# A change to a kernel

A Trainium2 kernel in Tile for eight cores. Each change is traced through the code before it is run; then its result is given, and at the end why.

## The inputs

From the reference program:

~~~python
kernel_name = 'mk_macaron_d1_jaxref_r4_05bff1'
~~~

The reference program's inputs, by name, type and shape, before any split over the cores:

~~~text
L0_attn_x: bfloat16 [2, 2048, 256]
L0_attn_Wp: bfloat16 [256, 40]
L0_attn_bp: bfloat16 [40]
L0_attn_Wv: bfloat16 [256, 256]
L0_attn_Wo: bfloat16 [256, 256]
L0_ffn_attn_nw: bfloat16 [256]
L0_ffn_attn_nb: bfloat16 [256]
L0_ffn_wg: bfloat16 [256, 8]
L0_ffn_inter_w: bfloat16 [8, 256, 1024]
L0_ffn_inter_b: bfloat16 [8, 1024]
L0_ffn_output_w: bfloat16 [8, 1024, 256]
L0_ffn_output_b: bfloat16 [8, 256]
L0_ffn_res_inter_w: bfloat16 [256, 1024]
L0_ffn_res_inter_b: bfloat16 [1024]
L0_ffn_res_output_w: bfloat16 [1024, 256]
L0_ffn_res_output_b: bfloat16 [256]
L0_ffn_res_coef: bfloat16 [256, 2]
~~~

## The kernel

This version passes the check below. Parts that the changes do not touch are left out, as marked.

~~~python
import concourse.bass as bass
import concourse.tile as tile
from concourse import mybir
from concourse.replica_groups import get_cc_xor_peer_info
F32 = mybir.dt.float32
F16 = mybir.dt.float16
BF16 = mybir.dt.bfloat16
I32 = mybir.dt.int32
U32 = mybir.dt.uint32
ALU = mybir.AluOpType
ACT = mybir.ActivationFunctionType
AX = mybir.AxisListType
GROUPS = [list(range(8))]
CORES = ("core_a", "core_b", "hbm")
def input_shard_spec():
    return {
        "L0_attn_x": (None, CORES, None),
        "L0_ffn_inter_w": (CORES, None, None),
        "L0_ffn_inter_b": (CORES, None),
        "L0_ffn_output_w": (CORES, None, None),
        "L0_ffn_output_b": (CORES, None),
    }
class Kernel:
    def __init__(self, tc, ins, outs):
        self.tc, self.nc, self.ins, self.out = tc, tc.nc, ins, outs[0]
    def constants(self, cp):
# ... lines 27 to 30 left out
        self.xbf = cp.tile([128, 4, 256], BF16, name="xbf")
        self.wgc = cp.tile([128, 2, 10], BF16, name="wgc_bf")
        self.colb = cp.tile([128, 20], BF16, name="colb")
        def column(lo, n, name, eng):
            src = ins[name][:] if len(ins[name].shape) == 1 else ins[name][0, :]
            eng.dma_start(out=self.colb[:, lo:lo + n], in_=src.rearrange("(k p) -> p k", p=128))
        nc.sync.dma_start(out=self.xbf[:, 0:2, :], in_=xv[0])
# ... lines 38 to 43 left out
        def load(name, shape, src, late=False):
            t = cp.tile(shape, BF16, name=name)
            if late:
                late_loads.append((t, src))
            else:
                nc.sync.dma_start(out=t[:], in_=src)
            return t
        def load_late(lo, hi):
            for t, src in late_loads[lo:hi]:
                first = t[0:1, 0:1] if len(t.shape) == 2 else t[0:1, 0, 0:1]
                nc.gpsimd.memset(first, 0.0)
                nc.sync.dma_start(out=t[:], in_=src)
        self.load_late = load_late
        column(12, 8, "L0_ffn_res_inter_b", nc.sync)
        self.rw1 = load("rw1", [128, 2, 1024], ins["L0_ffn_res_inter_w"].rearrange("(k p) n -> p k n", p=128))
        column(4, 8, "L0_ffn_inter_b", nc.sync)
        self.ew1 = load("ew1", [128, 2, 1024], ins["L0_ffn_inter_w"].rearrange("o (k p) n -> p (o k) n", p=128), late=True)
        self.ew2 = load("ew2", [128, 8, 256], ins["L0_ffn_output_w"].rearrange("o (k p) n -> p (o k) n", p=128), late=True)
        self.eb2 = load("eb2", [128, 256], ins["L0_ffn_output_b"][0, :].partition_broadcast(128), late=True)
        self.wv = load("wv", [128, 2, 256], ins["L0_attn_Wv"].rearrange("(k p) n -> p k n", p=128), late=True)
        self.wp = load("wp", [128, 2, 40], ins["L0_attn_Wp"].rearrange("(k p) n -> p k n", p=128), late=True)
        self.bp = load("bp", [128, 40], ins["L0_attn_bp"][:].partition_broadcast(128), late=True)
        self.rw2 = load("rw2", [128, 8, 256], ins["L0_ffn_res_output_w"].rearrange("(k p) n -> p k n", p=128), late=True)
        self.rb2 = load("rb2", [128, 256], ins["L0_ffn_res_output_b"][:].partition_broadcast(128), late=True)
        self.wo = load("wo", [128, 2, 256], ins["L0_attn_Wo"].rearrange("(k p) n -> p k n", p=128), late=True)
        ones = cp.tile([128, 128], F32, name="ones")
        nc.gpsimd.memset(ones[:], 1.0)
        def tile(name, shape, dt=F32, fill=None):
            t = cp.tile(shape, dt, name=name)
            if fill is not None:
                nc.gpsimd.memset(t[:], fill)
            return t
        def select(name, dt, op):
            t = tile(name, [128, 128], dt)
            nc.gpsimd.affine_select(out=t[:], in_=ones[:], compare_op=op, fill=0.0, base=0, pattern=[[1, 128]], channel_multiplier=-1)
            return t
        def ramp(ap, step, n, base=0, mult=0):
            nc.gpsimd.iota(ap, pattern=[[step, n]], base=base, channel_multiplier=mult, allow_small_or_imprecise_dtypes=True)
        self.fill = cp.tile([128, 512], BF16, name="fill")
        nc.vector.memset(self.fill[:], 0.5)
        self.idb = select("idb", BF16, ALU.is_equal)
        self.half = tile("half", [128, 4], fill=-0.5)
        self.epsr = tile("epsr", [128, 2], fill=1e-5)
        nc.gpsimd.memset(self.epsr[:, 1:2], 1e-17)
        self.onesb = tile("onesb", [1, 128], BF16, fill=1.0)
        self.ones256b = tile("ones256b", [128, 128], BF16, fill=1.0 / 256.0)
        onesh = tile("onesh", [128, 128], F16, fill=1.0)
        self.rev8 = tile("rev8", [128, 8])
        ramp(self.rev8[:], -1, 8, base=8)
        self.id16 = select("id16", F16, ALU.is_equal)
        self.zero = tile("zero", [32, 128], fill=0.0)
        self.io16 = tile("io16", [32, 512], F16)
        self.g1 = tile("g1", [64, 512], F16)
        self.g3 = tile("g3", [32, 512], F16)
        self.row = tile("row", [64, 130], F16)
        self.nrow = tile("nrow", [32, 130], F16)
        self.cols = tile("cols", [128, 20])
# ... lines 101 to 115 left out
        def setup_gate(ps):
            def step0():
                nc.gpsimd.tensor_copy(bcol[:], self.colb[:, 2:4].unsqueeze(2).to_broadcast([128, 2, 128]))
            def step1():
                nc.vector.tensor_tensor(out=gw[:], in0=self.wgc[:], in1=self.colb[:, 0:2].unsqueeze(2).to_broadcast([128, 2, 10]), op=ALU.mult)
            def step2():
                nc.vector.tensor_copy(self.g0h[:], gw[:])
            def step3():
                nc.vector.tensor_tensor(out=self.g0l[:], in0=gw[:], in1=self.g0h[:], op=ALU.subtract)
            def step4():
                self.pm = ps.tile([128, 2, 10], F32, name="pm", tag="po", bufs=2)
                for t, g in enumerate((self.g0h, self.g0l)):
                    for k in range(2):
                        nc.tensor.matmul(self.pm[:, 0, :], lhsT=onesh[:], rhs=g[:, k, :], start=t == 0 and k == 0, stop=t == 1 and k == 1)
                for k in range(2):
                    nc.tensor.matmul(self.pm[:, 1, :], lhsT=bcol[:, k, :], rhs=self.wgc[:, k, :], start=k == 0, stop=k == 1)
            def step5():
                nc.vector.tensor_copy(self.cols[:, 0:4], self.colb[:, 0:4])
                nc.vector.tensor_copy(self.csum[:], self.pm[:, 0, :])
                nc.vector.tensor_copy(self.bw[:], self.pm[:, 1, :])
            return step0, step1, step2, step3, step4, step5
        def centre_gate():
            nc.vector.scalar_tensor_tensor(out=gc[:], in0=self.csum[:].unsqueeze(1).to_broadcast([128, 2, 10]), scalar=-1.0 / 256.0, in1=gw[:],
                                           op0=ALU.mult, op1=ALU.add)
            nc.vector.tensor_copy(self.gh[:], gc[:])
            nc.vector.tensor_tensor(out=self.gl[:], in0=gc[:], in1=self.gh[:], op=ALU.subtract)
        self.centre_gate = centre_gate
        self.setup_gate = setup_gate
        def constants_route():
            self.id32 = select("id32", F32, ALU.is_equal)
            ramp(self.io16[:], 1, 512)
            ramp(self.g1[32:33, :], 1, 512)
        self.constants_route = constants_route
        def constants_late():
            self.upper = select("upper", F32, ALU.is_gt)
            self.upperi = select("upperi", F32, ALU.is_ge)
            nc.gpsimd.memset(self.row[32:33, :], 0.0)
            nc.gpsimd.memset(self.row[32:33, 128:129], 1.0)
            ramp(self.row[0:32, 129:130], 0, 1, mult=128)
            ramp(self.nrow[:, 129:130], 0, 1, mult=-128)
            ramp(io32[:], 1, 32)
            ramp(jcol[:], 0, 1, mult=1)
            self.ones16 = tile("ones16", [128, 1], F16, fill=1.0)
            self.upper16 = select("upper16", F16, ALU.is_gt)
        self.constants_late = constants_late
        def constants_attention():
            self.causal = select("causal", F16, ALU.is_ge)
            for d in range(5):
                nc.gpsimd.memset(wf[:, :, (1 << d):(2 << d)], sum(2.0 ** -k for k in range(d + 1, 6)) / 5.0)
            nc.gpsimd.memset(wf[:, :, 0:1], 0.0)
            for b in range(2):
                nc.gpsimd.memset(self.snd[b][:, :, :, 32:33], 1.0)
            nc.gpsimd.memset(self.kf[:, :, 0:1], 1.0)
            nc.gpsimd.memset(self.kt[:], 0.0)
            nc.gpsimd.memset(self.qt[:], 0.0)
        self.constants_attention = constants_attention
        def setup_routing():
            nc.vector.tensor_copy(self.cols[:, 4:20], self.colb[:, 4:20])
            nc.vector.tensor_copy(self.myrev[:], self.rev8[:, bass.ds(pid, 1)])
        self.setup_routing = setup_routing
        def setup_blocks():
            mp4 = tile("mp4", [32, 4])
            for b in range(2):
                nc.vector.tensor_scalar(out=mp4[:, 2 * b:2 * b + 2], in0=io32[:, bass.ds(pid * 2 + 16 * b, 2)], scalar1=jcol[:], scalar2=None, op0=ALU.is_gt)
            nc.vector.tensor_copy(self.mpre[:], mp4[:].unsqueeze(2).to_broadcast([32, 4, 128]))
        self.setup_blocks = setup_blocks
        def setup_wcol(ps):
            pw = ps.tile([128, 128], F16, name="pw", tag="sm")
            nc.tensor.transpose(pw[:], wf[:].rearrange("p a f -> p (a f)"), self.id16[:])
            nc.vector.tensor_copy(self.wcol[:], pw[:, 0:1])
        self.setup_wcol = setup_wcol
    def stat_tiles(self, sp):
        self.st = sp.tile([128, 4, 6], F32, name="st")
        self.mv = sp.tile([128, 4, 2], F32, name="mv")
        self.sq = sp.tile([128, 2, 4], F32, name="sq")
        self.rs = sp.tile([128, 2, 4], F32, name="rs")
        self.nms = sp.tile([128, 4], F32, name="nms")
        self.dum = sp.tile([128, 2], F32, name="dum")
    def bn(self, xt, i):
        self.nc.vector.bn_stats(out=self.st[:, i, :], in_=xt[:, i, :])
    def ag(self, i):
        self.nc.vector.bn_aggr(out=self.mv[:, i, :], in_=self.st[:, i, :])
    def eps(self, lo, hi, e):
        nc = self.nc
        nc.vector.tensor_scalar(out=self.sq[:, e, lo:hi], in0=self.mv[:, lo:hi, 1], scalar1=self.epsr[:, e:e + 1], scalar2=None, op0=ALU.add)
    def pow(self, lo, hi, e):
        self.nc.gpsimd.tensor_tensor(out=self.rs[:, e, lo:hi], in0=self.sq[:, e, lo:hi], in1=self.half[:, lo:hi], op=ALU.pow)
    def neg_mean(self, lo, hi, e):
        self.nc.vector.scalar_tensor_tensor(out=self.nms[:, lo:hi], in0=self.mv[:, lo:hi, 0], scalar=-1.0, in1=self.rs[:, e, lo:hi],
                                            op0=ALU.mult, op1=ALU.mult)
    def spin(self, n, cols=512):
        spun = self.pool.tile([128, 512], F32, name="spun", tag="ph", bufs=3)
        for _ in range(n):
            self.nc.tensor.matmul(spun[:, 0:cols], lhsT=self.fill[:, 0:128], rhs=self.fill[:, 0:cols], start=True, stop=True)
    def load_table(self, func):
        self.nc.scalar.activation(out=self.dum[:, 1:2], in_=self.dum[:, 0:1], func=func)
    def normed(self, z16, xt, i, e):
        self.nc.scalar.activation(out=z16[:, i, :], in_=xt[:, i, :], func=ACT.Identity, scale=self.rs[:, e, i:i + 1], bias=self.nms[:, i:i + 1])
    def send_z(self, cc, n, z16, i):
        zv = self.zall[n][:, :].rearrange("(b r i p) c -> b i p r c", b=2, r=8, p=128)
        return cc.remote_dma_broadcast_einops(zv[i // 2, i % 2], z16[:, i, :], remote_sem=self.sems[3 * n], repeat="R p c -> S p R c", exact_deps=True)
    def route(self, sp, cc, n, lg, lo, hi):
        nc = self.nc
        if lo == 0:
            self.lgs = sp.tile([128, 4, 10], F32, name="lgs")
            self.mx = sp.tile([128, 4, 2], F32, name="mx")
            self.oh = sp.tile([128, 4, 8], F32, name="oh")
            self.vme = sp.tile([128, 4], F32, name="vme")
# ... lines 224 to 227 left out
        if n == 0:
            nc.vector.tensor_tensor(out=lgs, in0=lg[:], in1=rs_all, op=ALU.mult)
        else:
            nc.vector.tensor_tensor(out=lgs, in0=lg[:], in1=self.lx[:, t, :], op=ALU.add)
            nc.vector.tensor_tensor(out=lgs, in0=lgs, in1=rs_all, op=ALU.mult)
        shift = self.gt[:] if n == 0 else self.bw[:].unsqueeze(1).to_broadcast([128, T, 10])
        nc.vector.tensor_tensor(out=lgs, in0=lgs, in1=shift, op=ALU.add)
        nc.vector.tensor_reduce(out=self.mx[:, t, 0], in_=lgs[:, :, 0:8], axis=AX.X, op=ALU.max)
# ... lines 236 to 241 left out
    def front(self, sp, pp, cc, xt):
        nc = self.nc
        z16 = sp.tile([128, 4, 256], F16, name="z16")
        xp = pp.tile([128, 2, 512], BF16, name="xp", tag="tr", bufs=2)
# ... lines 246 to 248 left out
        xs = sp.tile([128, 2, 512], BF16, name="xs")
        def half(h):
            nc.scalar.activation(out=xs[:, :, h * 256:(h + 1) * 256], in_=xp[:, :, h * 256:(h + 1) * 256], func=ACT.Copy)
        gate = self.setup_gate(pp)
        bn, ag = self.bn, self.ag
        eps, nm, pw = lambda lo, hi: self.eps(lo, hi, 1), lambda lo, hi: self.neg_mean(lo, hi, 1), lambda lo, hi: self.pow(lo, hi, 1)
        bn(xt, 0)
        ag(0)
# ... lines 257 to 280 left out
        lg = pp.tile([128, 4, 10], F32, name="lg", tag="sm")
# ... lines 282 to 291 left out
        self.gt = sp.tile([128, 4, 10], F32, name="gt")
# ... lines 293 to 297 left out
    def ffn(self, sp, pp, cc, n, xt, z16, lg, finish):
# ... lines 299 to 301 left out
        mv, rs, nms, cols = self.mv, self.rs, self.nms, self.cols
        self.route(sp, cc, n, lg, 0 if n == 0 else 2, 4)
        lgs, mx, vme = self.lgs, self.mx, self.vme
        rev = self.rev8[:].unsqueeze(1).to_broadcast([128, 4, 8])
# ... lines 306 to 312 left out
        zt = [pp.tile([128, 512], F16, name="zt", tag="tr", bufs=2) for _ in range(2)]
        for i in range(4):
            for k in range(2):
                nc.tensor.transpose(zt[k][:, i * 128:(i + 1) * 128], z16[:, i, k * 128:(k + 1) * 128], self.id16[:])
            if n == 1 and i < 3:
                self.spin(1)
        at16 = sp.tile([128, 2, 512], F16, name="at16")
        def affine(dst, src, k, eng):
            if eng is nc.scalar:
                nc.scalar.activation(out=dst, in_=src, func=ACT.Identity, scale=cols[:, k:k + 1], bias=cols[:, 2 + k:3 + k])
            else:
                nc.vector.tensor_scalar(out=dst, in0=src, scalar1=cols[:, k:k + 1], scalar2=cols[:, 2 + k:3 + k], op0=ALU.mult, op1=ALU.add)
        self.spin(3 if n == 0 else 4)
        affine(at16[:, 0, :], zt[0][:], 0, nc.scalar)
        affine(at16[:, 1, :], zt[1][:], 1, nc.vector)
# ... lines 328 to 331 left out
        hr = sp.tile([128, 8, 512], F16, name="hid")
        def res1(m):
            ph = pp.tile([128, 512], F32, name="ph", bufs=3)
            for k in range(2):
                nc.tensor.matmul(ph[:], lhsT=self.rw1[:, k, m * 128:(m + 1) * 128], rhs=at16[:, k, :], start=k == 0, stop=k == 1)
            nc.scalar.activation(out=hr[:, m, :], in_=ph[:], func=ACT.Gelu_apprx_tanh, bias=cols[:, 12 + m:13 + m])
        pos = []
        def res2(h):
            pos.append(pp.tile([128, 2, 256], F32, name="pr", tag="tr", bufs=2))
            for u in range(2):
                for k in range(8):
                    i = 2 * h + u
                    nc.tensor.matmul(pos[h][:, u, :], lhsT=hr[:, k, i * 128:(i + 1) * 128], rhs=self.rw2[:, k, :], start=k == 0, stop=k == 7)
        vflat = vall[:].rearrange("p b r i -> p (b r i)")
        vt = pp.tile([32, 128], F32, name="vt", tag="sm")
        nc.tensor.transpose(vt[:], vflat, self.id32[:])
        mt = sp.tile([32, 128], F32, name="mt")
        nc.vector.tensor_scalar(out=mt[:], in0=vt[:], scalar1=self.myrev[0:32, :], scalar2=None, op0=ALU.is_equal)
        cum = sp.tile([32, 128], F32, name="cum")
# ... lines 351 to 354 left out
        pb = pp.tile([32, 2], F32, name="pb", tag="sm")
        nc.tensor.matmul(pb[:, 0:1], lhsT=self.upper[0:32, 0:32], rhs=cum[:, 127:128], start=True, stop=True)
        nc.tensor.matmul(pb[:, 1:2], lhsT=self.upperi[0:32, 0:32], rhs=cum[:, 127:128], start=True, stop=True)
        res1(1)
        row, nrow, g1, g3 = self.row, self.nrow, self.g1, self.g3
        nc.gpsimd.tensor_scalar(out=nrow[:, 0:128], in0=cum[:], scalar1=-1.0, scalar2=0.0, op0=ALU.mult, op1=ALU.add)
        nc.vector.tensor_copy(row[0:32, 0:128], cum[:])
        nc.vector.tensor_scalar(out=g1[0:32, :], in0=self.io16[:], scalar1=pb[:, 0:1], scalar2=None, op0=ALU.is_ge)
        nc.vector.tensor_scalar(out=row[0:32, 128:129], in0=pb[:, 0:1], scalar1=-1.0, scalar2=None, op0=ALU.mult)
        nc.vector.tensor_copy(nrow[:, 128:129], pb[:, 0:1])
        nc.vector.tensor_scalar(out=g3[:], in0=self.io16[:], scalar1=pb[:, 1:2], scalar2=None, op0=ALU.is_ge)
        ct = sp.tile([128, 4], F32, name="ct")
        tok = sp.tile([128, 4], U32, name="tok")
        junk = sp.tile([128, 128], F16, name="junk")
        xe = sp.tile([128, 4, 256], F16, name="xe")
        sels = []
        for c in range(4):
            sel = pp.tile([128, 130], F32, name="sel", tag="tr" if c < 2 else "po", bufs=2)
            nc.tensor.matmul(sel[:], lhsT=g1[0:33, c * 128:(c + 1) * 128], rhs=row[0:33, :], start=True, stop=False)
            nc.tensor.matmul(sel[:], lhsT=g3[:, c * 128:(c + 1) * 128], rhs=nrow[:], start=False, stop=True)
            sels.append(sel)
            if c == 1:
# ... lines 377 to 382 left out
        for c in range(4):
            nc.gpsimd.indirect_dma_start(out=xe[:, c, :], out_offset=None, in_=zall[:, :],
                                         in_offset=bass.IndirectOffsetOnAxis(ap=tok[:, c:c + 1], axis=0))
        if n == 0:
            self.load_late(3, 99)
        oha = sp.tile([128, 8, 32], F16, name="oha")
        nc.vector.tensor_tensor(out=oha[:], in0=vflat.unsqueeze(1).to_broadcast([128, 8, 32]),
                                in1=self.rev8[:].unsqueeze(2).to_broadcast([128, 8, 32]), op=ALU.is_equal)
        oho = sp.tile([128, 4, 8], F16, name="oho")
# ... lines 392 to 400 left out
        pc = pp.tile([32, 8], F32, name="pc", tag="sm")
        for e in range(8):
            nc.tensor.matmul(pc[:, e:e + 1], lhsT=oha[:, e, :], rhs=self.ones16[:], start=True, stop=True)
        cnt = sp.tile([32, 8], F16, name="cnt")
        nc.vector.tensor_copy(cnt[:], pc[:])
# ... lines 406 to 408 left out
        ae = sp.tile([128, 2, 512], F16, name="ae")
        he = sp.tile([128, 8, 512], F16, name="hide")
        ye = sp.tile([128, 4, 256], F16, name="ye")
        def load_part(h):
            t0, T = parts[h]
            for k in range(2):
                xt_ = pp.tile([128, 256], F16, name="xet", tag="tr", bufs=2)
                for u in range(T):
                    nc.tensor.transpose(xt_[:, u * 128:(u + 1) * 128], xe[:, t0 + u, k * 128:(k + 1) * 128], self.id16[:])
                affine(ae[:, k, t0 * 128:(t0 + T) * 128], xt_[:, 0:T * 128], k, nc.scalar if k == 0 and h == 0 else nc.vector)
        def first(h, m):
            t0, T = parts[h]
            t = slice(t0 * 128, (t0 + T) * 128)
            ph = pp.tile([128, 256], F32, name="pf", tag="ph", bufs=3)
            for k in range(2):
                nc.tensor.matmul(ph[:, 0:T * 128], lhsT=self.ew1[:, k, m * 128:(m + 1) * 128], rhs=ae[:, k, t], start=k == 0, stop=k == 1)
            nc.scalar.activation(out=he[:, m, t], in_=ph[:, 0:T * 128], func=ACT.Gelu_apprx_tanh, bias=cols[:, 4 + m:5 + m])
        yv = yall[:, :].rearrange("(r i p) c -> i p r c", i=4, p=128)
        inc_y = 0
        def send_y(h):
            t0, T = parts[h]
            inc = 0
            for u in range(T):
                c = t0 + u
                nc.vector.tensor_tensor(out=ye[:, c, :], in0=pse[h][:, u, :], in1=self.eb2[:], op=ALU.add)
                inc += cc.remote_dma_broadcast_einops(yv[c], ye[:, c, :], remote_sem=s_y, repeat="R p c -> S p R c", exact_deps=True)
            return inc
        pse = {}
        def seconds(h, k):
            t0, T = parts[h]
            if k == 0:
                pse[h] = pp.tile([128, 2, 256], F32, name="po", bufs=2)
            for u in range(T):
                c = t0 + u
                nc.tensor.matmul(pse[h][:, u, :], lhsT=he[:, k, c * 128:(c + 1) * 128], rhs=self.ew2[:, k, :],
                                 start=k == 0 and u == 0, stop=k == 7, skip_group_check=True)
        pl = pp.tile([128, 4, 8], F32, name="pl", tag="sm")
        def places(lo, hi):
            for i in range(lo, hi):
                nc.tensor.matmul(pl[:, i, :], lhsT=self.upper16[:], rhs=oho[:, i, :], start=True, stop=False)
                nc.tensor.matmul(pl[:, i, :], lhsT=self.mpre[:, i, :], rhs=cnt[:], start=False, stop=True)
        load_part(0)
        places(0, 2)
# ... lines 452 to 454 left out
        lsel = sp.tile([128, 4, 8], F32, name="lsel")
        nc.vector.tensor_tensor(out=lsel[:], in0=pl[:], in1=oho[:], op=ALU.mult)
        loc = sp.tile([128, 4], F32, name="loc")
        nc.vector.tensor_reduce(out=loc[:], in_=lsel[:], axis=AX.X, op=ALU.add)
        sl = sp.tile([128, 4], F32, name="sl")
        nc.vector.tensor_scalar(out=sl[:], in0=vme[:], scalar1=-512.0, scalar2=4096.0, op0=ALU.mult, op1=ALU.add)
        slot = sp.tile([128, 4], U32, name="slot")
        nc.vector.scalar_tensor_tensor(out=slot[:], in0=loc[:], scalar=511.0, in1=sl[:], op0=ALU.min, op1=ALU.add)
        nc.vector.tensor_reduce(out=mx[:, :, 1], in_=lgs[:, :, 8:10], axis=AX.X, op=ALU.max)
        es = sp.tile([128, 4, 10], F32, name="es")
        nc.vector.tensor_tensor(out=es[:, :, 0:8], in0=lgs[:, :, 0:8], in1=mx8, op=ALU.subtract)
        nc.vector.tensor_tensor(out=es[:, :, 8:10], in0=lgs[:, :, 8:10], in1=mx[:, :, 1:2].to_broadcast([128, 4, 2]), op=ALU.subtract)
        bsc = sp.tile([128, 4, 2], F32, name="bsc")
        nc.vector.tensor_scalar(out=bsc[:, :, 0], in0=rs[:, 0, :], scalar1=0.5, scalar2=1.0, op0=ALU.mult, op1=ALU.add)
        nc.vector.scalar_tensor_tensor(out=bsc[:, :, 1], in0=mv[:, :, 0], scalar=-0.5, in1=rs[:, 0, :], op0=ALU.mult, op1=ALU.mult)
        base = sp.tile([128, 4, 256], F32, name="base")
        for i in range(4):
            nc.gpsimd.tensor_scalar(out=base[:, i, :], in0=xt[:, i, :], scalar1=bsc[:, i, 0:1], scalar2=bsc[:, i, 1:2], op0=ALU.mult, op1=ALU.add)
        for m in range(2, 27):
            if m in (5, 12):
                load_part(1 if m == 5 else 2)
            if m < 24:
                first(m // 8, m % 8)
# ... lines 478 to 483 left out
        sm = sp.tile([128, 4, 2], F32, name="sms")
# ... lines 485 to 487 left out
        hc0 = sp.tile([128, 4], F32, name="hc0")
        wm = sp.tile([128, 4], F32, name="wm")
# ... lines 490 to 505 left out
        me = sp.tile([128, 4, 256], F16, name="me")
        def mine(i):
            nc.gpsimd.indirect_dma_start(out=me[:, i, :], out_offset=None, in_=yall[:, :],
                                         in_offset=bass.IndirectOffsetOnAxis(ap=slot[:, i:i + 1], axis=0))
        for i in range(4):
# ... lines 511 to 515 left out
    def setup_lead(self, sp, pp):
        nc = self.nc
        pm = pp.tile([128, 512], F32, name="pm2", tag="ph", bufs=3)
        self.wvc = sp.tile([128, 2, 256], F16, name="wvc")
        self.wpc = sp.tile([128, 2, 40], F16, name="wpc")
        for w, o, wc, n in ((self.wp, 256, self.wpc, 40), (self.wv, 0, self.wvc, 256)):
            for k in range(2):
                nc.tensor.matmul(pm[:, o:o + n], lhsT=self.ones256b[:], rhs=w[:, k, :], start=k == 0, stop=k == 1)
        pms = sp.tile([128, 296], F32, name="pms")
        nc.scalar.activation(out=pms[:], in_=pm[:, 0:296], func=ACT.Copy)
        for w, o, wc, n in ((self.wp, 256, self.wpc, 40), (self.wv, 0, self.wvc, 256)):
            nc.gpsimd.tensor_tensor(out=wc[:], in0=w[:], in1=pms[:, o:o + n].unsqueeze(1).to_broadcast([128, 2, n]), op=ALU.subtract)
    def lead_turn(self, sp, pp, i):
        nc = self.nc
        ht = pp.tile([128, 2, 128], F16, name="ht", tag="tr", bufs=2)
        for k in range(2):
            nc.tensor.transpose(ht[:, k, :], self.h16[:, i, k * 128:(k + 1) * 128], self.id16[:])
        hts = sp.tile([128, 2, 128], F16, name="hts", bufs=4)
        nc.scalar.activation(out=hts[:], in_=ht[:], func=ACT.Copy)
        return hts
    def lead_product(self, pp, hts, apart=False):
        nc = self.nc
        pv = pp.tile([128, 512], F32, name="pv", tag="ph", bufs=3)
        pa = pp.tile([128, 40], F32, name="pa", tag="sm")[:] if apart else pv[:, 256:296]
        for k in range(2):
            nc.tensor.matmul(pa, lhsT=hts[:, k, :], rhs=self.wpc[:, k, :], start=k == 0, stop=k == 1)
        for k in range(2):
            nc.tensor.matmul(pv[:, 0:256], lhsT=hts[:, k, :], rhs=self.wvc[:, k, :], start=k == 0, stop=k == 1)
        return pv, pa
    def lead_values(self, pv, i, eng):
        nc, rs = self.nc, self.rs[:, 0, i:i + 1]
        out, src = self.snd[i // 2][:, :, i % 2, 0:32], pv[0][:, 0:256].rearrange("p (h d) -> p h d", h=8)
        if eng is nc.scalar:
            nc.scalar.activation(out=out, in_=src, func=ACT.Copy, scale=rs)
        else:
            nc.vector.tensor_scalar(out=out, in0=src, scalar1=rs, scalar2=None, op0=ALU.mult)
    def lead_paths(self, sp, pv, i):
        nc = self.nc
        lin = sp.tile([128, 40], F32, name="lin", bufs=2)
        nc.vector.scalar_tensor_tensor(out=lin[:], in0=pv[1], scalar=self.rs[:, 0, i:i + 1], in1=self.bp[:], op0=ALU.mult, op1=ALU.add)
        nc.scalar.activation(out=self.snd[i // 2][:, :, i % 2, 33:38], in_=lin[:].rearrange("p (h d) -> p h d", h=8), func=ACT.Tanh, scale=0.5)
    def exchange_heads(self, cc, b):
        part = self.rcv[:, 16 * b:16 * b + 16, :]
        s = self.sems[(6, 12)[b]]
        inc = cc.remote_dma_broadcast_einops(part.rearrange("p (r i) f -> p r (i f)", r=8), self.snd[b][:].rearrange("p s i f -> p s (i f)"),
                                             remote_sem=s, rearrange="R P S F -> S P R F")
        cc.wait_inc(s, inc, acquire=[part])
    def exchange_back(self, cc, b):
        s = self.sems[(7, 13)[b]]
        inc = cc.remote_dma_broadcast_einops(self.cr[b][:].rearrange("p r i d -> p r (i d)"),
                                             self.cs[:, 16 * b:16 * b + 16, :].rearrange("p (s i) d -> p s (i d)", s=8),
                                             remote_sem=s, rearrange="R P S F -> S P R F")
        cc.wait_inc(s, inc, acquire=[self.cr[b][:]])
    def turned_heads(self, sp, i, name):
        cta = sp.tile([128, 2, 4, 32], F16, name=name, bufs=2)
        self.nc.vector.tensor_copy(cta[:], self.cr[i // 2][:, :, i % 2, :].rearrange("p (k r) d -> p k r d", k=2))
        return cta
    def attend(self, sp, pp, ppool, cc):
        nc, kf, kt, qt, rcv, cs = self.nc, self.kf, self.kt, self.qt, self.rcv, self.cs
        offs = [0, 512, 1024, 896]
        def features(eng, lo, n):
            t = slice(lo, lo + n)
            for d in range(5):
                w = 1 << d
                eng.tensor_tensor(out=kf[:, t, w:2 * w], in0=kf[:, t, 0:w],
                                  in1=rcv[:, t, 33 + d:34 + d].to_broadcast([128, n, w]), op=ALU.mult)
        def flip(t0, n, pk):
            for x in range(n):
                nc.tensor.transpose(pk[0:32, x, :], kf[:, t0 + x, :], self.id16[:])
        def take(t0, n, pk, x=0):
            nc.vector.tensor_copy(qt[0:32, t0:t0 + n, :], pk[0:32, x:x + n, :])
        def keys(t0, n, eng):
            eng.tensor_scalar(out=kt[0:32, t0:t0 + n, :], in0=qt[0:32, t0:t0 + n, :], scalar1=self.wcol[0:32, :], scalar2=0.0, op0=ALU.mult, op1=ALU.add)
        def bounded(step):
            if step == 0:
                self.okc = sp.tile([128, 2], F32, name="okc")
                nc.vector.tensor_reduce(out=self.okc[:, 0:1], in_=rcv[:, :, 33:38], axis=AX.XY, op=ALU.max, apply_absolute_value=True)
                self.okh = sp.tile([128, 1], F16, name="okh")
                nc.vector.tensor_scalar(out=self.okh[:], in0=self.okc[:, 0:1], scalar1=1.0, scalar2=None, op0=ALU.is_le)
            elif step == 1:
                t = pp.tile([1, 1], F32, name="tp")
                nc.tensor.matmul(t[:], lhsT=self.okh[:], rhs=self.ones16[:], start=True, stop=True)
                self.okn = sp.tile([1, 1], I32, name="okn")
                nc.vector.tensor_copy(self.okn[:], t[:])
            else:
                self.bounded = nc.values_load(self.okn[:], engines=self.branching, min_val=0, max_val=128)
        chunks = []
        for nb, (b, Q) in enumerate(self.order):
            chunks += [(nb, "a"), (nb, "b")] + [(nb, c) for c in range(0, 4 * Q, 2)]
        state, psum = {}, {}
        avs = pp.tile([128, 2, 4, 64], F32, name="av", bufs=1)
        def score(n):
            nb, c = chunks[n]
            b, Q = self.order[nb]
            q0 = 16 * b + 4 * Q
            qall = qt[:, q0:q0 + 4, :].rearrange("f j t -> f (j t)")
            def mm(dst, j, lo):
                nc.tensor.matmul(dst, lhsT=kt[:, j, :], rhs=qall[:, lo:512], start=True, stop=True)
            s = psum[n] = pp.tile([128, 2, 512], F32, name="s", bufs=3)
            if c == "a":
                mm(s[:, 0, :], q0, 0)
                mm(s[:, 1, 0:384], q0 + 1, 128)
                mm(s[:, 1, 384:512], q0 + 3, 384)
            elif c == "b":
                mm(s[:, 0, 0:256], q0 + 2, 256)
            else:
                for u in range(2):
                    mm(s[:, u, :], 16 * b + c + u, 0)
        def exponent(n):
            nb, c = chunks[n]
            if nb not in state:
                state[nb] = (ppool.tile([128, 12, 512], F16, name="full"), ppool.tile([128, 1280], F16, name="diag"))
            full, diag = state[nb]
            s = psum.pop(n)
            if c == "a":
                nc.scalar.activation(out=diag[:, 0:1024], in_=s[:].rearrange("p a q -> p (a q)"), func=ACT.Exp)
                for t in (0, 1, 3):
                    nc.vector.tensor_tensor(out=diag[:, offs[t]:offs[t] + 128], in0=diag[:, offs[t]:offs[t] + 128], in1=self.causal[:], op=ALU.mult)
            elif c == "b":
                nc.scalar.activation(out=diag[:, 1024:1280], in_=s[:, 0, 0:256], func=ACT.Exp)
                nc.vector.tensor_tensor(out=diag[:, 1024:1152], in0=diag[:, 1024:1152], in1=self.causal[:], op=ALU.mult)
            else:
                nc.scalar.activation(out=full[:, c:c + 2, :], in_=s[:], func=ACT.Exp)
        def values(n):
# ... lines 640 to 645 left out
            if c == "a" or c == "b":
                for t in ((0, 1, 3) if c == "a" else (2,)):
                    for i in range(t, 4):
                        o = offs[t] + (i - t) * 128
                        todo.append((i, diag[:, o:o + 128], 4 * Q + t))
            else:
                todo = [(i, full[:, c + u, i * 128:(i + 1) * 128], c + u) for u in range(2) for i in range(4)]
            av = avs[:, nb % 2]
            for x, (i, lhs, jj) in enumerate(todo):
                nc.tensor.matmul(av[:, i, 0:33], lhsT=lhs, rhs=rcv[:, 16 * b + jj, 0:33], start=first and x == 0,
                                 stop=final and x == len(todo) - 1, skip_group_check=True)
            if final:
                q0 = 16 * b + 4 * Q
                rc = ppool.tile([128, 4, 1], F32, name="rc")
                nc.vector.reciprocal(rc[:], av[:, :, 32:33])
                nc.vector.tensor_tensor(out=cs[:, q0:q0 + 4, :], in0=av[:, :, 0:32], in1=rc[:].to_broadcast([128, 4, 32]), op=ALU.mult)
        def x_logits(step):
            if step < 4:
                part = (self.h16, self.l16)[step // 2]
                t = pp.tile([128, 2, 256], F16, name="tp")
                for u in range(2):
                    i = 2 * (step % 2) + u
                    for k in range(2):
                        nc.tensor.transpose(t[:, k, u * 128:(u + 1) * 128], part[:, i, k * 128:(k + 1) * 128], self.id16[:])
                if step % 2 == 0:
                    self.xs2[step // 2] = sp.tile([128, 2, 512], F16, name="xs2%d" % (step // 2))
                lo = 256 * (step % 2)
                nc.vector.tensor_copy(self.xs2[step // 2][:, :, lo:lo + 256], t[:])
            elif step < 6:
                t = pp.tile([128, 2, 10], F32, name="tp")
                terms = [(self.xs2[0], self.gh), (self.xs2[0], self.gl), (self.xs2[1], self.gh)]
                for u in range(2):
                    i = 2 * (step - 4) + u
                    for m, (x, g) in enumerate(terms):
                        for k in range(2):
                            nc.tensor.matmul(t[:, u, :], lhsT=x[:, k, i * 128:(i + 1) * 128], rhs=g[:, k, :],
                                             start=m == 0 and k == 0, stop=m == 2 and k == 1)
                nc.vector.tensor_copy(self.lx[:, 2 * (step - 4):2 * (step - 4) + 2, :], t[:])
            elif step == 6:
                t = pp.tile([128, 2, 256], BF16, name="tp")
                for j in range(2):
                    for k in range(2):
                        nc.tensor.transpose(t[:, k, j * 128:(j + 1) * 128], self.wo[:, j, k * 128:(k + 1) * 128], self.idb[:])
                self.wot = sp.tile([128, 2, 256], BF16, name="wot")
                nc.vector.tensor_copy(self.wot[:], t[:])
            else:
                t = pp.tile([128, 2, 10], F32, name="tp")
                for j in range(2):
                    for m, g in enumerate((self.gh, self.gl)):
                        for k in range(2):
                            nc.tensor.matmul(t[:, j, :], lhsT=self.wot[:, k, j * 128:(j + 1) * 128], rhs=g[:, k, :],
                                             start=m == 0 and k == 0, stop=m == 1 and k == 1)
                nc.vector.tensor_copy(self.wgh[:], t[:])
                nc.vector.tensor_tensor(out=self.wgl[:], in0=t[:], in1=self.wgh[:], op=ALU.subtract)
        own = {}
        def merge_0(step):
            i = step % 2
            if step < 2:
                if step == 0:
                    self.z16 = sp.tile([128, 4, 256], F16, name="z16")
                cta = self.turned_heads(sp, i, "cta")
                t = pp.tile([128, 2, 128], F16, name="tp")
                for k in range(2):
                    nc.tensor.transpose(t[:, k, :], cta[:, k, :, :].rearrange("p r d -> p (r d)"), self.id16[:])
                own[i] = sp.tile([128, 2, 128], F16, name="cts", bufs=4)
                nc.vector.tensor_copy(own[i][:], t[:])
            elif step < 4:
                t = pp.tile([128, 256], F32, name="tp")
                for k, part in enumerate((self.h16, self.l16)):
                    nc.tensor.matmul(t[:], lhsT=self.id16[:], rhs=part[:, i, :], start=k == 0, stop=False)
                for k in range(2):
                    nc.tensor.matmul(t[:], lhsT=own[i][:, k, :], rhs=self.wo[:, k, :], start=False, stop=k == 1)
                nc.vector.tensor_copy(self.x2[:, i, :], t[:])
                self.bn(self.x2, i)
                self.ag(i)
                self.eps(i, i + 1, 1)
                self.pow(i, i + 1, 1)
            elif step < 6:
                self.neg_mean(i, i + 1, 1)
                nc.vector.tensor_scalar(out=self.z16[:, i, :], in0=self.x2[:, i, :], scalar1=self.rs[:, 1, i:i + 1], scalar2=self.nms[:, i:i + 1],
                                        op0=ALU.mult, op1=ALU.add)
                inc = self.send_z(cc, 1, self.z16, i)
                self.inc_z = inc if i == 0 else self.inc_z + inc
            elif step == 6:
                own["lg"] = pp.tile([128, 2, 10], F32, name="tp")
                for u in range(2):
                    self.gate_products(own["lg"][:, u, :], own[u])
            else:
                self.route(sp, cc, 1, own["lg"], 0, 2)
        features(nc.vector, 12, 4)
        features(nc.gpsimd, 0, 12)
        def flipped(t0, eng, tag="tp"):
            pk = pp.tile([128, 4, 128], F16, name="tp") if tag == "tp" else pp.tile([128, 4, 128], F16, name="pk", tag="s", bufs=3)
            flip(t0, 4, pk)
            take(t0, 4, pk)
            keys(t0, 4, eng)
        flipped(12, nc.vector)
        flipped(0, nc.vector, "s")
        score(0)
        score(1)
        steps = {0: lambda: flipped(4, nc.vector), 1: lambda: flipped(8, nc.vector)}
        features(nc.gpsimd, 16, 16)
        nc.gpsimd.tensor_tensor(out=self.l16[:], in0=self.x1[:], in1=self.h16[:], op=ALU.subtract)
        for x in range(4):
            steps[3 + x] = lambda x=x: flipped(16 + 4 * x, nc.gpsimd)
        for x in range(8):
            steps[(7, 12, 13, 14, 15, 16, 19, 24)[x]] = lambda x=x: x_logits(x)
        N = len(chunks)
        steps[8] = lambda: bounded(0)
        steps[10] = lambda: bounded(1)
        steps[18] = lambda: bounded(2)
        for x in range(8):
            steps[26 + x] = lambda x=x: merge_0(x)
        for n in range(N):
            exponent(n)
            if n + 2 < N:
                score(n + 2)
            if n in (0, 1):
                steps[n]()
            if n > 1:
                values(n - 2)
            if n > 1 and n in steps:
                steps[n]()
            if n > 1 and chunks[n - 2][0] == 3 and chunks[n - 1][0] == 4:
                with self.tc.If(self.bounded < 128):
                    self.attend_shifted(sp, pp, 0)
                self.exchange_back(cc, 0)
        values(N - 2)
        values(N - 1)
    def attend_shifted(self, sp, pp, b):
        nc, tc, kt, qt, rcv, cs = self.nc, self.tc, self.kt, self.qt, self.rcv, self.cs
        at = sp.tile([128, 2048], F32, name="at")
        nc.gpsimd.iota(at[:], pattern=[[1, 2048]], base=0, channel_multiplier=0, allow_small_or_imprecise_dtypes=True)
        last = sp.tile([128, 16], F32, name="last")
        nc.gpsimd.iota(last[:], pattern=[[128, 16]], base=0, channel_multiplier=1, allow_small_or_imprecise_dtypes=True)
        low = sp.tile([128, 2048], F32, name="low")
        top = sp.tile([128, 2], F32, name="top")
        row = sp.tile([128, 16, 128], F16, name="prow")
        turned = sp.tile([128, 16, 128], F16, name="pturn")
        with tc.For_i(0, 16) as j:
            nc.vector.tensor_scalar(out=low[:], in0=at[:], scalar1=last[:, bass.ds(j, 1)], scalar2=-3e38, op0=ALU.is_gt, op1=ALU.mult)
            for x in range(4):
                t = pp.tile([128, 512], F32, name="tp")
                nc.tensor.matmul(t[:], lhsT=qt[:, bass.ds(j + 16 * b, 1), :].rearrange("f o t -> f (o t)"),
                                 rhs=kt[:, 16 * b + 4 * x:16 * b + 4 * x + 4, :].rearrange("f o t -> f (o t)"), start=True, stop=True)
                part = low[:, x * 512:(x + 1) * 512]
                nc.vector.tensor_tensor(out=part, in0=t[:], in1=part, op=ALU.add)
            nc.vector.tensor_reduce(out=top[:, 0:1], in_=low[:], axis=AX.X, op=ALU.max)
            nc.vector.tensor_scalar(out=top[:, 1:2], in0=top[:, 0:1], scalar1=-1.0, scalar2=None, op0=ALU.mult)
            nc.scalar.activation(out=row[:].rearrange("p a k -> p (a k)"), in_=low[:], func=ACT.Exp, bias=top[:, 1:2])
            for g in range(2):
                t = pp.tile([128, 8, 128], F16, name="tp")
                for x in range(8):
                    nc.tensor.transpose(t[:, x, :], row[:, 8 * g + x, :], self.id16[:])
                nc.vector.tensor_copy(turned[:, 8 * g:8 * g + 8, :], t[:])
            av = pp.tile([128, 33], F32, name="tp")
            for x in range(16):
                nc.tensor.matmul(av[:], lhsT=turned[:, x, :], rhs=rcv[:, 16 * b + x, 0:33], start=x == 0, stop=x == 15)
            nc.vector.reciprocal(top[:, 1:2], av[:, 32:33])
            nc.vector.tensor_scalar(out=cs[:, bass.ds(j + 16 * b, 1), :].rearrange("p o f -> p (o f)"), in0=av[:, 0:32], scalar1=top[:, 1:2],
                                    scalar2=None, op0=ALU.mult)
    def gate_products(self, out, cts):
        for t, g in enumerate((self.wgh, self.wgl)):
            for k in range(2):
                self.nc.tensor.matmul(out, lhsT=cts[:, k, :], rhs=g[:, k, :], start=t == 0 and k == 0, stop=t == 1 and k == 1)
    def merge(self, sp, pp, cc, xo):
        nc, z16 = self.nc, self.z16
        self.exchange_back(cc, 1)
        lg = pp.tile([128, 2, 10], F32, name="lg", tag="sm")
        ctss, sums = {}, {}
        for i in (2, 3):
            sums[i] = pp.tile([128, 256], F32, name="pq", tag="po", bufs=2)
            for k, part in enumerate((self.h16, self.l16)):
                nc.tensor.matmul(sums[i][:], lhsT=self.id16[:], rhs=part[:, i, :], start=k == 0, stop=False)
        self.spin(4)
        ctas = {i: self.turned_heads(sp, i, "cta") for i in (2, 3)}
        for i in (2, 3):
            pt = pp.tile([128, 2, 128], F16, name="pt", tag="tr", bufs=2)
            for k in range(2):
                nc.tensor.transpose(pt[:, k, :], ctas[i][:, k, :, :].rearrange("p r d -> p (r d)"), self.id16[:])
            ctss[i] = sp.tile([128, 2, 128], F16, name="cts", bufs=4)
            if i == 2:
                nc.scalar.activation(out=ctss[i][:], in_=pt[:], func=ACT.Copy)
            else:
                nc.vector.tensor_copy(ctss[i][:], pt[:])
        for i in (2, 3):
            for k in range(2):
                nc.tensor.matmul(sums[i][:], lhsT=ctss[i][:, k, :], rhs=self.wo[:, k, :], start=False, stop=k == 1)
            nc.vector.bn_stats(out=self.st[:, i, :], in_=sums[i][:])
        for i in (2, 3):
            self.ag(i)
            self.gate_products(lg[:, i - 2, :], ctss[i])
        self.eps(2, 4, 1)
        self.pow(2, 4, 1)
        self.neg_mean(2, 4, 1)
        for i in (2, 3):
            nc.scalar.activation(out=z16[:, i, :], in_=sums[i][:], func=ACT.Identity, scale=self.rs[:, 1, i:i + 1], bias=self.nms[:, i:i + 1])
        def keep():
            for i in (2, 3):
                nc.vector.tensor_copy(xo[:, i, :], sums[i][:])
        self.spin(4)
        return z16, lg, keep
    def to_rank_0(self, cc, every, part):
        for arm in self.tc.SwitchCoreId([mybir.EngineType.Pool], n=128):
            r = arm.logical % 8
            for i in part:
                s = self.sems[8 + i]
                if r:
                    to = get_cc_xor_peer_info(arm.logical, r)
                    cc.remote_dma(every[:, r, i, :], every[:, 0, i, :], remote_sem=s, pid=to.peer_pid, routing_id=to.peer_routing_id,
                                  dma_engine_mask=to.peer_dma_mask)
                else:
                    inc = sum(get_cc_xor_peer_info(arm.logical ^ x, x).peer_dma_mask.bit_count() for x in range(1, 8))
                    cc.wait_inc(s, inc, acquire=[every[:, 1:8, i, :]])
    def run(self):
# ... lines 861 to 864 left out
        with tc.sbuf_pool(name="cp", bufs=1) as cp, tc.sbuf_pool(name="sp", bufs=1) as sp:
            self.zall = [nc.dram_tensor("zall%d" % n, [4096, 256], F16) for n in range(2)]
            self.yall = [nc.dram_tensor("yall%d" % n, [4096, 256], F16) for n in range(2)]
            self.vall = [cp.tile([128, 2, 8, 2], F32, name="vall%d" % n) for n in range(2)]
            self.snd = [cp.tile([128, 8, 2, 38], F16, name="snd%d" % b) for b in range(2)]
            self.rcv = cp.tile([128, 32, 38], F16, name="rcv")
            self.cs = cp.tile([128, 32, 32], F16, name="cs")
            self.cr = [cp.tile([128, 8, 2, 32], F16, name="cr%d" % b) for b in range(2)]
            self.kf = cp.tile([128, 32, 32], F16, name="kf")
            self.kt = cp.tile([128, 32, 128], F16, name="kt")
            self.qt = cp.tile([128, 32, 128], F16, name="qt")
            self.lx = cp.tile([128, 4, 10], F32, name="lx")
            self.wgh = cp.tile([128, 2, 10], F16, name="wgh")
            self.wgl = cp.tile([128, 2, 10], F16, name="wgl")
            self.xs2 = {}
            every = cp.tile([128, 8, 4, 256], BF16, name="every")
            x1 = self.x1 = cp.tile([128, 4, 256], F32, name="x1")
            x2 = self.x2 = cp.tile([128, 4, 256], F32, name="x2")
            self.h16 = cp.tile([128, 4, 256], F16, name="h16")
            self.l16 = cp.tile([128, 4, 256], F16, name="l16")
            shared = [a[:, :] for a in self.zall + self.yall] + [v[:] for v in self.vall]
            shared += [self.rcv[:], every[:]] + [c[:] for c in self.cr]
            with tc.collective(replica_groups=GROUPS, shared_outs=shared, sems=14) as cc:
                self.sems = cc.sems
                with tc.psum_pool(name="psf0", bufs=1, reuse_waits="tile") as pp, tc.manual_schedule(**order):
# ... lines 890 to 895 left out
                    def finish0(me, wm, base):
                        def total(i):
                            nc.vector.scalar_tensor_tensor(out=x1[:, i, :], in0=me[:, i, :], scalar=wm[:, i:i + 1], in1=base[:, i, :],
                                                           op0=ALU.mult, op1=ALU.add)
                        bn, ag = lambda i: self.bn(x1, i), self.ag
                        def root(lo, hi):
                            self.eps(lo, hi, 0)
                            self.pow(lo, hi, 0)
                        def half(i):
                            nc.scalar.activation(out=self.h16[:, i, :], in_=x1[:, i, :], func=ACT.Copy)
                        turn = lambda i: self.lead_turn(sp, pp, i)
                        product = lambda t: self.lead_product(pp, t)
                        values = lambda pv, i: self.lead_values(pv, i, nc.scalar)
                        paths = lambda pv, i: self.lead_paths(sp, pv, i)
                        total(0)
                        half(0)
# ... lines 912 to 934 left out
                        total(3)
                        nc.gpsimd.tensor_copy(self.h16[:, 3, :], x1[:, 3, :])
                        bn(3)
                        t3 = turn(3)
                        ag(3)
                        root(3, 4)
                        p3 = self.lead_product(pp, t3, True)
                        values(p2, 2)
                        paths(p2, 2)
# ... lines 944 to 947 left out
                with tc.psum_pool(name="psa", bufs=1, reuse_waits="tile") as pp, tc.sbuf_pool(name="pp", bufs=2) as ppool, tc.manual_schedule(**order):
                    self.branching = mybir.ALL_ENGINES
                    self.attend(sp, pp, ppool, cc)
                    with tc.If(self.bounded < 128):
                        self.attend_shifted(sp, pp, 1)
                    self.load_table(ACT.Gelu_apprx_tanh)
                with tc.psum_pool(name="psf1", bufs=1, reuse_waits="tile") as pp, tc.manual_schedule(**order):
# ... lines 955 to 957 left out
                    def finish1(me, wm, base):
                        for part in ((0, 1, 2, 3),):
                            for i in part:
                                nc.vector.scalar_tensor_tensor(out=every[:, 0, i, :], in0=me[:, i, :], scalar=wm[:, i:i + 1], in1=base[:, i, :],
                                                               op0=ALU.mult, op1=ALU.add)
                            self.to_rank_0(cc, every, part)
                        with tc.If(self.rank < 1):
                            for b in range(2):
                                nc.sync.dma_start(out=self.out[b, 0:256, :].rearrange("(i p) d -> p i d", p=128), in_=every[:, 0, 2 * b:2 * b + 2, :])
                                for i in range(2):
                                    nc.sync.dma_start(out=o[b, i][:, 1:8, :], in_=every[:, 1:8, 2 * b + i, :])
                    self.ffn(sp, pp, cc, 1, x2, z16, lg, finish1)
def kernel(tc, ins, outs):
    Kernel(tc, ins, outs).run()
~~~

## The check

Each version is built for the chip and then run in the instruction-level simulator with its race detector on. The run must end, and the outputs must be finite and agree with the reference within bounds. A version can fail by a data race, a semaphore race, a deadlock, NaN or inf, wrong values, a read of memory that it has not written, or a refusal by the build. The simulator fills memory that was never written with NaN and refuses most reads of bytes that still belong to an earlier tile. Tile gives a tile its slot at its first write; tiles of one tag take their slots in the order in which the code first writes them, while other ready work may be reordered; a deadlock over slots is found when the kernel is built.

## Change 1, to the kernel above

~~~diff
--- before.py
+++ after.py
@@ -747,19 +747,23 @@
         features(nc.gpsimd, 16, 16)
         nc.gpsimd.tensor_tensor(out=self.l16[:], in0=self.x1[:], in1=self.h16[:], op=ALU.subtract)
         for x in range(4):
-            steps[3 + x] = lambda x=x: flipped(16 + 4 * x, nc.gpsimd)
+            steps[(3, 5, 6, 7)[x]] = lambda x=x: flipped(16 + 4 * x, nc.gpsimd)
         for x in range(8):
-            steps[(7, 12, 13, 14, 15, 16, 19, 24)[x]] = lambda x=x: x_logits(x)
+            steps[(12, 13, 14, 15, 18, 19, 24, 25)[x]] = lambda x=x: x_logits(x)
         N = len(chunks)
         steps[8] = lambda: bounded(0)
         steps[10] = lambda: bounded(1)
-        steps[18] = lambda: bounded(2)
+        steps[17] = lambda: bounded(2)
         for x in range(8):
             steps[26 + x] = lambda x=x: merge_0(x)
         for n in range(N):
             exponent(n)
             if n + 2 < N:
                 score(n + 2)
+            else:
+                spun = pp.tile([128, 256], F32, name="tp")
+                for _ in range(4):
+                    nc.tensor.matmul(spun[:], lhsT=self.fill[:, 0:128], rhs=self.fill[:, 0:256], start=True, stop=True)
             if n in (0, 1):
                 steps[n]()
             if n > 1:
@@ -784,20 +788,20 @@
         turned = sp.tile([128, 16, 128], F16, name="pturn")
         with tc.For_i(0, 16) as j:
             nc.vector.tensor_scalar(out=low[:], in0=at[:], scalar1=last[:, bass.ds(j, 1)], scalar2=-3e38, op0=ALU.is_gt, op1=ALU.mult)
-            for x in range(4):
-                t = pp.tile([128, 512], F32, name="tp")
+            for x in range(8):
+                t = pp.tile([128, 256], F32, name="tp")
                 nc.tensor.matmul(t[:], lhsT=qt[:, bass.ds(j + 16 * b, 1), :].rearrange("f o t -> f (o t)"),
-                                 rhs=kt[:, 16 * b + 4 * x:16 * b + 4 * x + 4, :].rearrange("f o t -> f (o t)"), start=True, stop=True)
-                part = low[:, x * 512:(x + 1) * 512]
+                                 rhs=kt[:, 16 * b + 2 * x:16 * b + 2 * x + 2, :].rearrange("f o t -> f (o t)"), start=True, stop=True)
+                part = low[:, x * 256:(x + 1) * 256]
                 nc.vector.tensor_tensor(out=part, in0=t[:], in1=part, op=ALU.add)
             nc.vector.tensor_reduce(out=top[:, 0:1], in_=low[:], axis=AX.X, op=ALU.max)
             nc.vector.tensor_scalar(out=top[:, 1:2], in0=top[:, 0:1], scalar1=-1.0, scalar2=None, op0=ALU.mult)
             nc.scalar.activation(out=row[:].rearrange("p a k -> p (a k)"), in_=low[:], func=ACT.Exp, bias=top[:, 1:2])
-            for g in range(2):
-                t = pp.tile([128, 8, 128], F16, name="tp")
-                for x in range(8):
-                    nc.tensor.transpose(t[:, x, :], row[:, 8 * g + x, :], self.id16[:])
-                nc.vector.tensor_copy(turned[:, 8 * g:8 * g + 8, :], t[:])
+            for g in range(4):
+                t = pp.tile([128, 4, 128], F16, name="tp")
+                for x in range(4):
+                    nc.tensor.transpose(t[:, x, :], row[:, 4 * g + x, :], self.id16[:])
+                nc.vector.tensor_copy(turned[:, 4 * g:4 * g + 4, :], t[:])
             av = pp.tile([128, 33], F32, name="tp")
             for x in range(16):
                 nc.tensor.matmul(av[:], lhsT=turned[:, x, :], rhs=rcv[:, 16 * b + x, 0:33], start=x == 0, stop=x == 15)
~~~

### Trace

1. The hunks in order.
   - `steps[3 + x]` becomes `steps[(3, 5, 6, 7)[x]]` for the four `flipped(16 + 4 * x, nc.gpsimd)` calls. This touches PSUM tag `tp`, `qt` and `kt`.
   - The `x_logits` trips move from (7,12,13,14,15,16,19,24) to (12,13,14,15,18,19,24,25). This touches `tp`, `xs2`, `lx`, `wot`, `wgh`, `wgl`.
   - `bounded(2)` moves from trip 18 to trip 17. This touches `okn` and a register on every branching engine.
   - A new `else` branch makes a `tp` tile `spun` `[128, 256]` F32 with four matmuls from `self.fill`.
   - In `attend_shifted` the score tile is halved to `[128, 256]` with 8 trips, and the turning tile to `[128, 4, 128]` F16 with 4 trips. Both are tag `tp`, and they index `kt`, `low`, `row` and `turned`.

2. Trip count. Each block adds `(nb, "a"), (nb, "b")` and `range(0, 4 * Q, 2)`, which is 2 + 2Q chunks. `self.order` is set in unseen lines. The test `chunks[n - 2][0] == 3 and chunks[n - 1][0] == 4` puts a send of `cs[:, 0:16]` after block 3, so blocks 0 to 3 are batch 0 with Q in 0..3. That gives 8 + 12 = 20 chunks per batch and N = 40. The If is reached at n = 21.

3. Dictionary keys. Does a new key overwrite another step? The keys are now 0, 1; 3, 5, 6, 7; 8, 10, 17; 12, 13, 14, 15, 18, 19, 24, 25; 26 to 33. All 25 are distinct, so no step is lost. All are below 40, and those above 1 run under `if n > 1 and n in steps`.

4. Keys of batch 1. Could a score read `kt` or `qt` before `flipped` writes them? Batch 1 begins at chunk 20, which `score(n + 2)` issues at n = 18. The four flips cover tiles 16–19 at n = 3, 20–23 at 5, 24–27 at 6 and 28–31 at 7. The last is eleven trips before the first reader. Batch 0 flips are unchanged: `score(4)` at n = 2 needs at most what `flipped(4)` wrote at n = 0. The features of tiles 16 to 31 come from `features(nc.gpsimd, 16, 16)`, written in the code before the loop, so the transposes have a recorded producer.

5. The `x_logits` chain, by trip.
   - n = 12 and 13 create `xs2[0]` and fill columns 0–255, then 256–511, from `h16`.
   - n = 14 and 15 do the same for `xs2[1]` from `l16`, which is subtracted before the loop.
   - n = 18 and 19 are steps 4 and 5: each reads both `xs2` tiles and writes two rows of `lx`.
   - n = 24 writes `wot`; n = 25 reads it and writes `wgh` and `wgl`.

   Readers: `merge_0(6)` at n = 32 calls `gate_products` on `wgh` and `wgl`, and `merge_0(7)` at n = 33 calls `route`, which adds `self.lx[:, t, :]` for rows 0 to 1. Every producer precedes its reader. Rows 2 and 3 are read in the later pool.

6. Does any of these straddle the If at n = 21 with a live `tp` tile? Steps 18 and 19 each end with `nc.vector.tensor_copy(self.lx[...], t[:])`, the last read of their tile. Step 24 comes after the If. The only `tp` tile held across trips is `own["lg"]`, created at n = 32 and read at n = 33, with no other `tp` allocation between. So the single slot never has a holder waiting on a later claimant.

7. `bounded(2)` at 17. `values_load(self.okn[:] ...)` needs `okn`, written by vector in `bounded(1)` at n = 10. That needs `okh` from n = 8 and `ones16`. The value is first used by `tc.If(self.bounded < 128)` at n = 21, and again after `attend`. One trip earlier still lies between writer and reader. The load waits only for work seven trips back, so no cycle arises.

8. The new `spun`. The condition `n + 2 < N` fails at n = 38 and n = 39, giving two tiles of four matmuls. Operands: `lhsT` is 128 by 128 BF16 and `rhs` 128 by 256 BF16, both SBUF; the output is 1 KiB of F32 in PSUM, under the 2 KiB bank limit the Trainium skill's "PSUM — Partial Sum Buffer" gives. `fill` is set by `nc.vector.memset(self.fill[:], 0.5)` in `cp`, which is still open.

9. Can `spun` wait for ever for its slot? The preceding `tp` tile is `own["lg"]`, read by `route` at n = 33. `route` needs `lx`, the statistics of `x2`, and `pow` on gpsimd, all from work no later than n = 33; its lines 236 to 241 are left out. The printed lines show no dependence on TensorE work after n = 33. The matmuls of `values(36)`, queued behind `spun`, are thus only delayed. The second `spun` follows the first on the same engine; nobody reads either, so its release rests on its matmuls alone. `spin` in the printed code likewise writes a tile that is never read, which is legal here.

10. Does `start=True` in `spun` disturb an open group? `avs` accumulates across trips, and the same PSUM page says a first matmul clears bits over its whole bank. `avs` is 2 × 4 × 64 × 4 = 2048 bytes, a full bank. The three `s` tiles are 4 KiB each, six banks. `tp` takes the eighth, since PSUM tiles are padded to a bank. The largest `tp` tile falls from 2 KiB to 1 KiB (`[128, 2, 256]` F16 or `[128, 256]` F32), but still fills one padded bank. The total remains eight banks, and `av` shares none of them with `tp`.

11. `attend_shifted` indices. For b = 1: x = 0 reads `kt` 16:18 into `low` 0:256; x = 3 reads 22:24 into 768:1024; x = 7 reads 30:32 into 1792:2048. Each is 2 × 128 = 256 columns, matching `t`. For g = 3, `row` 12 to 15 goes into `turned[:, 12:16, :]`, and `t` holds four transposes, 1 KiB. All of `low` and `turned` is covered. Each tile's last reader is written before the next tile's first writer, so one slot suffices.

12. Is that body executed? `okc` is the maximum absolute value of tanh outputs, so `is_le 1.0` should hold on all 128 partitions and `bounded` be 128. The branch is then skipped. It must still build, and step 11 found legal shapes. The second If follows the last `spun`, whose only accessor engine is TensorE.

13. Weighing. No fault was found. The riskiest access is `spun` at n = 38 taking the only `tp` slot from `own["lg"]`; it is closed by `self.route(sp, cc, 1, own["lg"], 0, 2)` at n = 33, the last reader, which waits for nothing later on TensorE. The hidden `self.order` and scheduling options leave a small residue of doubt. The forecast is a pass.

Verdict before the run: it passes the check (chance of passing: 90 in 100).

### Result

The version passed the check.

## Why change 1 passed

A near version read memory that it had not written, or went out of bounds:

~~~text
concourse.bass_interp.WorkerFailure: Worker process crashed during simulation: 1 (exit code 1), 2 (exit code 1), 3 (exit code 1), 4 (exit code 1), 5 (exit code 1), 6 (exit code 1), 7 (exit code 1), 8 (exit code 1)
Worker 1 raised RuntimeError: Attempt to read data for sbuf tensor lx_111 (id: 17) accessed memory that's uninitialized
(The other workers' errors are in this exception's `raised`, and on stderr.)
~~~

From that version to this one:

~~~diff
--- before.py
+++ after.py
@@ -754,5 +754,5 @@
         steps[8] = lambda: bounded(0)
         steps[10] = lambda: bounded(1)
-        steps[18] = lambda: bounded(2)
+        steps[17] = lambda: bounded(2)
         for x in range(8):
             steps[26 + x] = lambda x=x: merge_0(x)
~~~

The pass rests on the step table holding 25 distinct keys. The change puts `x_logits` on `steps[(12, 13, 14, 15, 18, 19, 24, 25)[x]]`, so key 18 now belongs to `x_logits(4)`. The dictionary is filled before the loop, and a later assignment to one key silently replaces the earlier one. `steps[17] = lambda: bounded(2)` stands below the `x_logits` assignments, and its move to 17 keeps both callables alive.

In the near version `steps[18] = lambda: bounded(2)` replaces `x_logits(4)`. That trip alone runs `nc.vector.tensor_copy(self.lx[:, 2 * (step - 4):2 * (step - 4) + 2, :], t[:])` for rows 0 and 1. Trip 33 then calls `self.route(sp, cc, 1, own["lg"], 0, 2)`, whose add reads `self.lx[:, t, :]`. The message names `lx_111` as uninitialized, likely at that add.

The earlier kernel could keep `bounded(2)` on 18 because its `x_logits` keys were 7, 12, 13, 14, 15, 16, 19 and 24. The rule comes from the code, a Python dictionary, and the uninitialized read from the message. The load at 17 still follows `bounded(1)` at 10 and precedes the branch at 21. On a chip, the lost writer would leave stale `lx` rows in the gate logits; not run.

The trace in hindsight. The forecast was right. Step 3 decided it: the listed keys number 2 + 4 + 3 + 8 + 8 = 25, all distinct, and key 18 holds only `x_logits(4)`. Step 5 then named the writer and the reader of `lx`.

Step 2 inferred the trip counts, since `self.order` is left out: 8 + 12 = 20 chunks per batch is a reading of the printed test. Step 9 rested partly on `route`, with lines left out; the pass settles that the build found no slot deadlock around `spun`. It also settles the residual doubt in step 13 for the simulator. The trace put the riskiest access at `spun`, while the near run shows the shared key was the closer danger, which step 3 had closed.

To carry over. When a change renumbers entries in a step table filled by several assignments, list every key and look for one assigned twice; a later assignment drops the earlier step, and its outputs stay unwritten.
